# A change to a kernel

A Trainium2 kernel in raw Bass. Each change is traced through the code before it is run; then its result is given, and at the end why.

## The inputs

From the reference program:

~~~python
kernel_name = 'mk_flamingo_gated_d2_seqx_r4_b6da94'
~~~

The reference program's inputs, by name, type and shape:

~~~text
x: float32 [4, 512, 512]
ctx_2048: float32 [4, 512, 512]
mask_BxSxS2_ff0: float32 [4, 512, 512]
g_xattn: float32 [2]
g_ffn: float32 [2]
L0_ffn_w_r: float32 [512]
L0_ffn_b_r: float32 []
L0_ffn_w1: float32 [512, 2048]
L0_ffn_b1: float32 [2048]
L0_ffn_w2: float32 [2048, 512]
L0_ffn_b2: float32 [512]
L1_xattn_wq: float32 [512, 512]
L1_xattn_bq: float32 [512]
L1_xattn_wk: float32 [512, 512]
L1_xattn_bk: float32 [512]
L1_xattn_wv: float32 [512, 512]
L1_xattn_bv: float32 [512]
L1_xattn_wo: float32 [512, 512]
L1_xattn_bo: float32 [512]
L1_ffn_W1: float32 [2048, 512]
L1_ffn_W2: float32 [512, 2048]
~~~

## The kernel

This version passes the check below. Parts that the changes do not touch are left out, as marked.

~~~python
from contextlib import ExitStack
import concourse.bass as bass
from concourse import mybir
F32 = mybir.dt.float32
BF16 = mybir.dt.bfloat16
I32 = mybir.dt.int32
I16 = mybir.dt.int16
F32R = mybir.dt.float32r
FP8 = mybir.dt.float8e4
ALU = mybir.AluOpType
ACT = mybir.ActivationFunctionType
AX = mybir.AxisListType
P = 128
# ... lines 14 to 19 left out
TURN = ROUND + LOW
RSQRT_SEED = 0x5F3759DF
NEWTON_STEPS = 3
LOWEST = 3.0e38
def rows(ap, b):
    return ap[b].rearrange("(t p) c -> p t c", p=P)
class Link:
    def __init__(self, eng, semaphore, per, b):
        self.eng, self.sem, self.per, self.b, self.count = eng, semaphore, per, b, 0
    def wait(self):
        self.eng.wait_ge(self.sem, self.b * self.per + self.count)
    def __call__(self, ins):
        ins.then_inc(self.sem, 1)
        self.count += 1
        self.wait()
def layer_norm_stats(dve, link, src, stats):
    for t in range(src.shape[1]):
        dve.bn_stats(stats[:, t, :], src[:, t, :]).then_inc(link.sem, 1)
        link.count += 1
def layer_norm_root(dve, link, stats, mv, var, rstd, nr_a, nr_b):
# ... lines 40 to 60 left out
):
    with ExitStack() as ctx:
        sh = Shared()
        C = x.shape[2]
        def sb(name, shape, dt=F32):
            return ctx.enter_context(nc.sbuf_tensor(name, shape, dt))
        sh.ident = sb("ident", [P, P])
        sh.ident_b = sb("ident_b", [P, P], BF16)
        sh.ones = sb("ones", [P, P])
        sh.gates = sb("gates", [P, 4])
        sh.w_amax = sb("w_amax", [P, 2, C // P])
        sh.w_scale = sb("w_scale", [P, 2, C // P])
        sh.w_inv = sb("w_inv", [P, 2, C // P])
# ... lines 74 to 80 stand in the diff
def layer0(nc, sh, x, ctx_in, g_xattn, g_ffn, w_r, b_r, w1, b1, w2, b2, wq, wk, wv, wo, x_mid):
    B, S, C = x.shape
    DF = w1.shape[1]
    T = S // P
    CT_ = C // P
    FT = DF // P
    PAIRS = FT // 2
    KEEP = S // 2
    JT = KEEP // P
    SIG_SCALE = float(S) ** -0.5
    assert B == CT_
    ident, ident_b, ones, gates, psum = sh.ident, sh.ident_b, sh.ones, sh.gates, sh.psum
    gate_x0, gate_f0 = gates[:, 0:1], gates[:, 2:3]
    with ExitStack() as ctx:
        def sb(name, shape, dt=F32):
            return ctx.enter_context(nc.sbuf_tensor(name, shape, dt))
        def region(name, nbytes):
            sb(name, [P, nbytes // 4])
            return nc.sbuf_base - nbytes
        def at(name, shape, dt, offset):
            return nc.alloc_sbuf_tensor_at(name, shape, dt, offset=offset)
# ... lines 102 to 119 stand in the diff
        b1_col = sb("b1_col", [P, FT])
        b2_row = sb("b2_row", [P, C])
        w1_hi = sb("w1_hi", [P, CT_, DF], F32R)
        w1_raw = at("w1_raw", [P, CT_, DF], F32, w1_lo_at)
        w1_lo = at("w1_lo", [P, CT_, DF], F32R, w1_lo_at)
        w2_sb = at("w2_sb", [P, FT, C], F32, w2_at)
        stats = sb("stats", [P, T, 6])
        mv = sb("mv", [P, T, 2])
        var = sb("var", [P, T])
# ... lines 129 to 166 stand in the diff
        chain_b = sem("chain_b")
        gates_ready = sem("gates_ready")
        xn_ready = sem("xn_ready")
        xn_hi_ready = sem("xn_hi_ready")
        xn_lo_ready = sem("xn_lo_ready")
        c_hi_ready = sem("c_hi_ready")
        c_lo_ready = sem("c_lo_ready")
        ctxT_psum = sem("ctxT_psum")
        ctxT_hi_ready = sem("ctxT_hi_ready")
        ctxT_lo_ready = sem("ctxT_lo_ready")
        sig_psum = sem("sig_psum")
# ... lines 178 to 180 left out
        xattn_psum = sem("xattn_psum")
        x1_ready = sem("x1_ready")
# ... lines 183 to 208 stand in the diff
                pool.dma_start(w1_raw[:, 0, :], w1[0:P, :]).then_inc(w1_loaded, 16)
                pool.memset(ident[:, :], 0.0).then_inc(pool_const, 1)
# ... lines 211 to 238 stand in the diff
                sp.dma_start(c_in[:, :, :], rows(ctx_in, 0)).then_inc(c_loaded, 16)
                def next_inputs(b):
                    sp.wait_ge(xn_ready, b * T + T)
                    sp.dma_start(xres[:, b + 1, :, :], rows(x, b + 1)).then_inc(x_loaded, 16)
# ... lines 243 to 262 stand in the diff
            def _(act):
                act.dma_start(gates[:, 0:2], g_xattn.partition_broadcast(P)).then_inc(gates_loaded, 16)
                act.dma_start(gates[:, 2:4], g_ffn.partition_broadcast(P)).then_inc(gates_loaded, 16)
                act.dma_start(w_r_row[:, :], w_r.partition_broadcast(P)).then_inc(consts_loaded, 16)
                act.dma_start(b_r_col[:, :], b_r.partition_broadcast(P)).then_inc(consts_loaded, 16)
# ... lines 268 to 274 left out
                def normed_highs(n):
                    for t in range(T):
                        act.wait_ge(xn_ready, n * T + t + 1)
                        act.copy(xn_hi[:, t, :], xn[:, t, :]).then_inc(xn_hi_ready, 1)
                def sigmoid(b, n):
                    act.wait_ge(sig_psum, b * CT_ + n + 1)
# ... lines 281 to 286 stand in the diff
                        act.wait_ge(ctxT_psum, b * CT_ + c + 1)
# ... lines 288 to 346 stand in the diff
                    (l_hi, l_lo), (r_hi, r_lo) = left, right
                    pe.matmul(dst, l_hi, r_hi, start=start, stop=False)
# ... lines 349 to 354 stand in the diff
                                pe.wait_ge(xn_lo_ready, b * T + t + 1)
                                pe.wait_ge(c_lo_ready, b * T + t + 1)
                            mm = three(psum[n][:, :], [p[:, t, n * P:(n + 1) * P] for p in (xn_hi, xn_lo)],
                                       [p[:, t, :] for p in (c_hi, c_lo)], t == 0, t == T - 1)
                        mm.then_inc(sig_psum, 1)
                        if n == 0:
                            pe.wait_ge(x1_ready, b * T + 1)
                            for c in range(CT_):
                                for t in range(T):
                                    mm = pe.transpose(psum[4 + c][:, t * P:(t + 1) * P], c_in[:, t, c * P:(c + 1) * P],
                                                      ident[:, :])
# ... lines 366 to 372 stand in the diff
                            mm = three(psum[4 + v][:, :], [p[:, n, v * P:(v + 1) * P] for p in (ctxT_hi, ctxT_lo)],
                                       [p[:, n, :] for p in (sig_hi, sig_lo)], n == 0, n == CT_ - 1)
                            if n == CT_ - 1:
# ... lines 376 to 456 stand in the diff
                    layer_norm_stats(dve, link, xres[:, b, :, :], stats)
                def normed(link, b):
                    layer_norm_root(dve, link, stats, mv, var, rstd, nr_a, nr_b)
                    for t in range(T):
                        dve.tensor_scalar(xn[:, t, :], xres[:, b, t, :], mv[:, t, 0:1], rstd[:, t:t + 1],
                                          ALU.subtract, ALU.mult).then_inc(xn_ready, 1)
                def normed_lows(n):
                    for t in range(T):
                        dve.wait_ge(xn_hi_ready, n * T + t + 1)
                        dve.tensor_tensor(xn_lo[:, t, :], xn[:, t, :], xn_hi[:, t, :].bitcast(F32),
                                          ALU.subtract).then_inc(xn_lo_ready, 1)
                def sig_low(b, n):
                    dve.wait_ge(sig_hi_ready, b * CT_ + n + 1)
                    dve.tensor_tensor(sig_lo[:, n, :], sig[:, n, :], sig_hi[:, n, :].bitcast(F32),
                                      ALU.subtract).then_inc(sig_lo_ready, 1)
                def residual(b):
                    for t in range(T):
# ... lines 474 to 534 stand in the diff
                        link(dve.tensor_reduce(sh.w_amax[:, i, :], w[:, :, :], AX.X, ALU.max, apply_absolute_value=True))
                        link(dve.tensor_scalar(sh.w_scale[:, i, :], sh.w_amax[:, i, :], 1.0 / QMAX, W8_EPS,
                                               ALU.mult, ALU.max))
                        link(dve.reciprocal(sh.w_inv[:, i, :], sh.w_scale[:, i, :]))
                        for t in range(CT_):
                            dve.tensor_scalar(w[:, t, :], w[:, t, :], sh.w_inv[:, i, t:t + 1], ROUND,
                                              ALU.mult, ALU.add).then_inc(link.sem, 1)
                            link.count += 1
# ... lines 543 to 570 stand in the diff
                normed_lows(0)
# ... lines 572 to 579 stand in the diff
                feed_forward(B - 1, False)
def layer1(nc, sh, x_mid, ctx_in, mask, bq, bk, bv, bo, bw1, bw2, out):
    B, S, C = x_mid.shape
    DF = bw1.shape[0]
    T = S // P
    CT_ = C // P
    FT = DF // P
# ... lines 587 to 593 left out
    ident, ident_b, ones, psum, psum_b, psum_i = sh.ident, sh.ident_b, sh.ones, sh.psum, sh.psum_b, sh.psum_i
    gate_x1, gate_f1 = sh.gates[:, 1:2], sh.gates[:, 3:4]
    with ExitStack() as ctx:
        def sb(name, shape, dt=F32):
            return ctx.enter_context(nc.sbuf_tensor(name, shape, dt))
        def region(name, nbytes):
            sb(name, [P, nbytes // 4])
            return nc.sbuf_base - nbytes
        def at(name, shape, dt, offset):
            return nc.alloc_sbuf_tensor_at(name, shape, dt, offset=offset)
        def sem(name):
            return ctx.enter_context(nc.semaphore(name))
        K = 1024
# ... lines 607 to 634 left out
        x_in = at("x_in2", [P, T, C], F32, x_at)
        m_in = at("m_in", [P, T, S], F32, m_at)
        xres = at("xres2", [P, T, C], F32, xres_at)
        xn = sb("xn2", [P, T, C])
        stats = sb("stats2", [P, T, 6])
        mv = sb("mv2", [P, T, 2])
        var = sb("var2", [P, T])
        rstd = sb("rstd2", [P, T])
        nr_a = sb("nr_a2", [P, T])
        nr_b = sb("nr_b2", [P, T])
# ... lines 645 to 703 left out
        x_loaded = sem("x_loaded2")
# ... lines 705 to 707 left out
        ctxT_psum = sem("ctxT_psum2")
# ... lines 709 to 733 left out
        score_psum = sem("score_psum2")
# ... lines 735 to 755 left out
        SCORE_BANKS, TURN_BANKS = 3, 3
# ... lines 757 to 771 left out
        LN_LINKS = 2 * T + 3 + 3 * NEWTON_STEPS
# ... lines 773 to 785 left out
        with nc.Block() as block:
# ... lines 787 to 796 left out
            def _(sp):
# ... lines 798 to 806 left out
                def stack_queries(b, q_hi, q_lo):
                    for half in range(2):
                        sp.wait_ge(q_hi_ready, b * CT_ + 2 * half + 2)
                        sp.wait_ge(q_lo_ready, b * CT_ + 2 * half + 2)
                        for g, part in enumerate((q_hi, q_hi, q_lo, q_lo)):
                            for r in range(HPG):
                                heads = slice(2 * half * HPG + r, 2 * (half + 1) * HPG, HPG)
                                sp.dma_start(q4[HD * g:HD * (g + 1), heads, :].bitcast(F32),
# ... lines 815 to 820 stand in the diff
                sp.dma_start(bk_col[:, :], bk.rearrange("(c p) -> p c", p=P),
                             allow_slow_non_contiguous=True).then_inc(bias_cols_loaded, 16)
# ... lines 823 to 826 left out
                sp.dma_start(bv_row[:, :], bv.partition_broadcast(P)).then_inc(bias_rows_loaded, 16)
                sp.dma_start(bo_row[:, :], bo.partition_broadcast(P)).then_inc(bias_rows_loaded, 16)
# ... lines 829 to 835 stand in the diff
                stack_keys(0)
                sp.wait_ge(bw_whole_ready, 8)
                stack_queries(0, q_hi0, q_lo0)
                for b in range(B - 1):
                    sp.wait_ge(x_used, b * T + T)
                    load_context(b + 1, c_in)
                    sp.wait_ge(ctxT_psum, (b + 2) * CT_)
                    sp.dma_start(x_in[:, :, :], rows(x_mid, b + 1)).then_inc(x_loaded, 16)
                    stack_keys(b + 1)
                    stack_queries(b + 1, q_hi, q_lo)
                    for half in range(2):
                        sp.wait_ge(q_stacked[half], (b + 2) * 16 * STACKS)
                    sp.dma_start(m_in[:, :, :], rows(mask, b + 1)).then_inc(m_loaded, 16)
                    sp.wait_ge(x_done, b * T + T + 1)
                    sp.dma_start(rows(out, b), xres[:, :, :]).then_inc(out_stored, 16)
# ... lines 851 to 1135 left out
                def up(b, t, more=False):
                    for f in range(FQ):
                        if more and f == 2:
                            pe.wait_ge(q_scaled, (b + 2) * CT_)
                        if t >= 1:
                            pe.wait_ge(h_ready, (b * T + t - 1) * FQ + f + 1)
                        hold(psum[2 + f])
                        for c in range(CT_):
                            mm = pe.matmul(psum[2 + f][:, :], qxT[:, c, t * P:(t + 1) * P],
                                           bw1T[:, c, 512 * f:512 * f + 512], start=(c == 0), stop=(c == CT_ - 1))
                        mm.then_inc(h_psum, 1)
# ... lines 1147 to 1294 left out
                def normed(link, src):
                    layer_norm(dve, link, src)
                    for t in range(T):
                        dve.tensor_scalar(xn[:, t, :], src[:, t, :], mv[:, t, 0:1], rstd[:, t:t + 1],
                                          ALU.subtract, ALU.mult).then_inc(link.sem, 1)
                        link.count += 1
                    link.wait()
# ... lines 1302 to 1420 left out
                def residual(b, t):
                    dve.wait_ge(down_psum, b * T + t + 1)
                    dve.scalar_tensor_tensor(xres[:, t, :], psum[6 + t % 2][:, :], gscale[:, t:t + 1], xres[:, t, :],
                                             ALU.mult, ALU.add).then_inc(x_done, 1)
# ... lines 1425 to 1526 left out
    shape = tuple(inputs['x'].shape)
    x_mid = nc.dram_tensor("x_mid_dram", shape, _mybir.dt.float32, kind="Internal").ap()
# ... lines 1529 to 1532 left out
~~~

## The check

Each version is built for the chip and then run in the instruction-level simulator with its race detector on. The run must end, and the outputs must be finite and agree with the reference within bounds. A version can fail by a data race, a semaphore race, a deadlock, NaN or inf, wrong values, a read of memory that it has not written, or a refusal by the build. The simulator fills memory that was never written with NaN and refuses most reads of bytes that still belong to an earlier tile.

## Change 1, to the kernel above

~~~diff
--- before.py
+++ after.py
@@ -74,7 +74,8 @@
         sh.psum = [ctx.enter_context(nc.psum_tensor(f"psum{i}", [P, 512], F32)) for i in range(8)]
         sh.psum_b = [t[:, :].bitcast(BF16) for t in sh.psum]
         sh.psum_i = [t[:, :].bitcast(I16) for t in sh.psum]
-        sh.x2_stored = ctx.enter_context(nc.semaphore("x2_stored"))
+        sh.ids = sb("ids", [P, x.shape[0], 2], I32)
+        sh.x2_stored = [ctx.enter_context(nc.semaphore(f"x2_stored_{b}")) for b in range(x.shape[0])]
         sh.front = nc.sbuf_base
         layer0(nc, sh, x, ctx_in, g_xattn, g_ffn, w_r, b_r, w1, b1, w2, b2, wq, wk, wv, wo, x_mid)
         layer1(nc, sh, x_mid, ctx_in, mask, bq, bk, bv, bo, bw1, bw2, out)
@@ -102,18 +103,21 @@
         def sem(name):
             return ctx.enter_context(nc.semaphore(name))
         K = 1024
-        xn = sb("xn", [P, T, C])
+        XW = C + 8
         xres = sb("xres", [P, B, T, C])
-        xn_hi = sb("xn_hi", [P, T, C], F32R)
-        xn_lo = sb("xn_lo", [P, T, C], F32R)
+        x_sel = [sb(f"x_sel{i}", [P, JT, C]) for i in range(2)]
+        xn_at = region("xn_at", 8 * K + 128)
+        xn = at("xn", [P, T, C], F32, xn_at)
+        xnr_ff = at("xnr_ff", [P, T, XW], F32, xn_at)
+        parts_at = region("parts_at", 16 * K)
+        xn_hi = at("xn_hi", [P, T, C], F32R, parts_at)
+        xn_lo = at("xn_lo", [P, T, C], F32R, parts_at + 8 * K)
         w_in = [at(f"w_in{i}", [P, CT_, C], F32, sh.front + 8 * K * i) for i in range(4)]
         w_whole = at("w_whole", [P, 2, CT_, C], BF16, sh.front + 40 * K)
         w1_lo_at = region("w1_lo_at", 32 * K)
-        w2_at = region("w2_at", 32 * K)
+        w2_at = region("w2_at", 32 * K + 128)
         ctxT_at = region("ctxT_at", 16 * K)
         sig_at = region("sig_at", 16 * K)
-        rank_at = region("rank_at", 6 * K)
-        slot = sb("slot", [P, KEEP])
         earlier = sb("earlier", [P, T, S], BF16)
         w_r_row = sb("w_r_row", [P, C])
         b_r_col = sb("b_r_col", [P, 1])
@@ -129,38 +133,41 @@
         rstd = sb("rstd", [P, T])
         nr_a = sb("nr_a", [P, T])
         nr_b = sb("nr_b", [P, T])
+        stats_r = sb("stats_r", [P, T, 6])
+        mv_r = sb("mv_r", [P, T, 2])
+        rstd_r = sb("rstd_r", [P, T])
         c_in = at("c_in", [P, T, C], F32, w2_at)
         c_hi = at("c_hi", [P, T, C], F32R, w2_at + 8 * K)
         c_lo = at("c_lo", [P, T, C], F32R, w2_at + 16 * K)
+        xnr_first = at("xnr_first", [P, T, XW], F32, w2_at + 24 * K)
         ctxT_hi = at("ctxT_hi", [P, CT_, S], F32R, ctxT_at)
         ctxT_lo = at("ctxT_lo", [P, CT_, S], F32R, ctxT_at + 8 * K)
         sig_hi = at("sig_hi", [P, CT_, C], F32R, sig_at)
         sig = at("sig", [P, CT_, C], F32, sig_at + 8 * K)
         sig_lo = at("sig_lo", [P, CT_, C], F32R, sig_at + 8 * K)
-        slot_i = at("slot_i", [P, KEEP], I32, rank_at)
-        score_row = at("score_row", [P, S], F32, rank_at)
-        rank_a = at("rank_a", [P, S], F32, rank_at + 2 * K)
-        rank_b = at("rank_b", [P, S], F32, rank_at + 4 * K)
-        onehot = sb("onehot", [P, T, KEEP], F32R)
-        xselT_hi = at("xselT_hi", [P, CT_, KEEP], F32R, ctxT_at)
-        xselT_lo = at("xselT_lo", [P, CT_, KEEP], F32R, ctxT_at + 4 * K)
-        onehotT = at("onehotT", [P, JT, S], F32R, ctxT_at + 8 * K)
+        score_row = sb("score_row", [P, S])
+        rank_a = sb("rank_a", [P, S])
+        xselT_hi = [at(f"xselT_hi{i}", [P, CT_, KEEP], F32R, (parts_at, ctxT_at)[i]) for i in range(2)]
+        xselT_lo = [at(f"xselT_lo{i}", [P, CT_, KEEP], F32R, (parts_at, ctxT_at)[i] + 4 * K) for i in range(2)]
+        xn_sel = at("xn_sel", [P, JT, XW], F32, parts_at + 8 * K)
         RING = 8
         hT = at("hT", [P, RING, KEEP], F32, sig_at)
-        osel_hi = at("osel_hi", [P, JT, C], F32R, sig_at + 8 * K)
-        osel = at("osel", [P, JT, C], F32, sig_at + 12 * K)
-        osel_lo = at("osel_lo", [P, JT, C], F32R, sig_at + 12 * K)
         score = sb("score", [P, T])
         score_b = sb("score_b", [P, T])
         rank = sb("rank", [P, T])
+        rank_i = sb("rank_i", [P, T], I32)
+        token_i = sb("token_i", [P, T], I32)
+        token = sb("token", [P, T])
         primer = sb("primer", [P, 2])
+        sel_dram = [nc.dram_tensor(f"sel_dram{b}", (KEEP, XW), F32, kind="Internal").ap() for b in range(B)]
+        x_mid_rows = x_mid.rearrange("b s c -> (b s) c")
         pool_const = sem("pool_const")
         consts_loaded = sem("consts_loaded")
         gates_loaded = sem("gates_loaded")
         w1_loaded = sem("w1_loaded")
         w1_hi_ready = sem("w1_hi_ready")
         w1_lo_ready = sem("w1_lo_ready")
-        w2_loaded = sem("w2_loaded")
+        w2_loaded = [sem(f"w2_loaded_{i}") for i in range(4)]
         x_loaded = sem("x_loaded")
         c_loaded = sem("c_loaded")
         chain_a = sem("chain_a")
@@ -183,26 +190,32 @@
         score_ready = sem("score_ready")
         score_psum = sem("score_psum")
         score_row_ready = sem("score_row_ready")
-        onehot_ready = sem("onehot_ready")
+        index_ready = sem("index_ready")
+        xn_sel_stored = sem("xn_sel_stored")
+        xn_sel_loaded = sem("xn_sel_loaded")
         xsel_psum = sem("xsel_psum")
         xsel_hi_ready = sem("xsel_hi_ready")
         xsel_lo_ready = sem("xsel_lo_ready")
-        onehotT_psum = sem("onehotT_psum")
-        onehotT_ready = sem("onehotT_ready")
+        ids_ready = sem("ids_ready")
+        x_sel_loaded = sem("x_sel_loaded")
+        x_sel_ready = sem("x_sel_ready")
+        b2_ready = sem("b2_ready")
         h_psum = sem("h_psum")
         h_ready = sem("h_ready")
         osel_psum = sem("osel_psum")
-        osel_ready = sem("osel_ready")
-        osel_hi_ready = sem("osel_hi_ready")
-        osel_lo_ready = sem("osel_lo_ready")
-        ffn_psum = sem("ffn_psum")
         x2_ready = sem("x2_ready")
+        x1_stored = sem("x1_stored")
+        xnr_ready = sem("xnr_ready")
         x2_stored = sh.x2_stored
         w_loaded = [sem(f"w_loaded_{n}") for n in ("wv", "wq", "wo", "wk")]
         chain_w = sem("chain_w")
         LN_LINKS = 2 * T + 3 + 3 * NEWTON_STEPS
         CHAIN_A = LN_LINKS
-        CHAIN_B = LN_LINKS + 3 * T
+        CHAIN_B = LN_LINKS + 3 * T + 1
+        def xnr(b):
+            return xnr_first if b == 0 else xnr_ff
+        def sel_bank(i):
+            return psum[(2, 3)[i]] if i < 2 else psum[(5, 6)[i % 2]]
         with nc.Block() as block:
             @block.gpsimd
             def _(pool):
@@ -211,28 +224,65 @@
                 pool.memset(ident_b[:, :], 0.0).then_inc(pool_const, 1)
                 pool.memset(ones[:, :], 1.0).then_inc(pool_const, 1)
                 pool.memset(earlier[:, :, :], 1.0).then_inc(pool_const, 1)
-                pool.iota(slot_i[:, :], pattern=[[1, KEEP]], base=0, channel_multiplier=0).then_inc(pool_const, 1)
+                pool.iota(token_i[:, :], pattern=[[P, T]], base=0, channel_multiplier=1).then_inc(pool_const, 1)
                 pool.wait_ge(pool_const, 5)
                 for d in (ident, ident_b):
                     pool.affine_select(out=d[:, :], in_=d[:, :], compare_op=ALU.not_equal, fill=1.0, base=0,
                                        pattern=[[-1, P]], channel_multiplier=1).then_inc(pool_const, 1)
                 pool.affine_select(out=earlier[:, :, :], in_=earlier[:, :, :], compare_op=ALU.is_gt, fill=0.0, base=0,
                                    pattern=[[P, T], [-1, S]], channel_multiplier=1).then_inc(pool_const, 1)
-                pool.tensor_copy(slot[:, :], slot_i[:, :]).then_inc(pool_const, 1)
+                pool.tensor_copy(token[:, :], token_i[:, :]).then_inc(pool_const, 1)
                 def context_lows(b):
                     for t in range(T):
                         pool.wait_ge(c_hi_ready, b * T + t + 1)
                         pool.tensor_tensor(c_lo[:, t, :], c_in[:, t, :], c_hi[:, t, :].bitcast(F32),
                                            ALU.subtract).then_inc(c_lo_ready, 1)
+                def select(b):
+                    for t in range(T):
+                        pool.wait_ge(index_ready, b * T + t + 1)
+                        pool.indirect_dma_start(
+                            sel_dram[b][:, :], bass.IndirectOffsetOnAxis(ap=rank_i[:, t:t + 1], axis=0),
+                            xnr(b)[:, t, :], None, bounds_check=KEEP - 1, oob_is_err=False).then_inc(xn_sel_stored, 16)
+                def fetch(b):
+                    pool.wait_ge(xn_sel_loaded, 16 * (b + 1))
+                    pool.tensor_copy(sh.ids[:, b, :], xn_sel[:, :, C]).then_inc(ids_ready, 1)
+                    pool.wait_ge(ids_ready, b + 1)
+                    pool.wait_ge(x1_stored, 16 * (b + 1))
+                    if b >= 2:
+                        pool.wait_ge(x2_stored[b - 2], 16 * JT)
+                    for j in range(JT):
+                        pool.indirect_dma_start(
+                            x_sel[b % 2][:, j, :], None, x_mid_rows,
+                            bass.IndirectOffsetOnAxis(ap=sh.ids[:, b, j:j + 1], axis=0)).then_inc(x_sel_loaded, 16)
+                    pool.wait_ge(x_sel_loaded, 16 * JT * (b + 1))
+                    if b == 0:
+                        pool.wait_ge(b2_ready, 1)
+                    pool.tensor_tensor(x_sel[b % 2][:, :, :], x_sel[b % 2][:, :, :],
+                                       b2_row[:, :].unsqueeze(1).broadcast_to([P, JT, C]), ALU.add).then_inc(x_sel_ready, 1)
+                def put_back(b):
+                    for j in range(JT):
+                        pool.wait_ge(x2_ready, b * JT + j + 1)
+                        pool.indirect_dma_start(
+                            x_mid_rows, bass.IndirectOffsetOnAxis(ap=sh.ids[:, b, j:j + 1], axis=0),
+                            x_sel[b % 2][:, j, :], None).then_inc(x2_stored[b], 16)
+                def w1_low(k):
+                    pool.wait_ge(w1_hi_ready, k + 1)
+                    pool.tensor_tensor(w1_lo[:, k, :], w1_raw[:, k, :], w1_hi[:, k, :].bitcast(F32),
+                                       ALU.subtract).then_inc(w1_lo_ready, 1)
                 context_lows(0)
-                for b in range(B):
+                for b in range(B - 1):
                     pool.wait_ge(w1_loaded, b * 16 + 16)
-                    if b + 1 < B:
-                        pool.dma_start(w1_raw[:, b + 1, :], w1[(b + 1) * P:(b + 2) * P, :]).then_inc(w1_loaded, 16)
-                        context_lows(b + 1)
-                    pool.wait_ge(w1_hi_ready, b + 1)
-                    pool.tensor_tensor(w1_lo[:, b, :], w1_raw[:, b, :], w1_hi[:, b, :].bitcast(F32),
-                                       ALU.subtract).then_inc(w1_lo_ready, 1)
+                    pool.dma_start(w1_raw[:, b + 1, :], w1[(b + 1) * P:(b + 2) * P, :]).then_inc(w1_loaded, 16)
+                    context_lows(b + 1)
+                    w1_low(b)
+                w1_low(B - 1)
+                select(0)
+                fetch(0)
+                for b in range(1, B):
+                    select(b)
+                    fetch(b)
+                    put_back(b - 1)
+                put_back(B - 1)
             @block.sync
             def _(sp):
                 sp.dma_start(xres[:, 0, :, :], rows(x, 0)).then_inc(x_loaded, 16)
@@ -243,20 +293,41 @@
                     sp.wait_ge(ctxT_psum, b * CT_ + CT_)
                     sp.wait_ge(c_lo_ready, b * T + T)
                     sp.dma_start(c_in[:, :, :], rows(ctx_in, b + 1)).then_inc(c_loaded, 16)
+                def store_x1(b):
+                    sp.wait_ge(x1_ready, b * T + T + 1)
+                    sp.dma_start(rows(x_mid, b), xres[:, b, :, :]).then_inc(x1_stored, 16)
+                    sp.wait_ge(x1_stored, 16 * (b + 1))
+                def load_selected(b):
+                    sp.wait_ge(xn_sel_stored, 16 * T * (b + 1))
+                    if b >= 1:
+                        sp.wait_ge(xsel_psum, 2 * b)
+                        sp.wait_ge(ids_ready, b)
+                    else:
+                        sp.wait_ge(sig_psum, B * CT_)
+                    sp.dma_start(xn_sel[:, :, :], sel_dram[b].rearrange("(j p) c -> p j c", p=P)).then_inc(xn_sel_loaded, 16)
+                def load_weight(n, b):
+                    sp.wait_ge(xnr_ready, T * (b + 1))
+                    w = (wv, wq, wo, wk)[n]
+                    sp.dma_start(w_in[n][:, :, :], w.rearrange("(t p) c -> p t c", p=P)).then_inc(w_loaded[n], 16)
                 for b in range(B - 1):
                     next_inputs(b)
-                sp.wait_ge(sig_psum, B * CT_)
-                sp.dma_start(w2_sb[:, :, :], w2.rearrange("(f p) c -> p f c", p=P)).then_inc(w2_loaded, 16)
-                for b in range(B):
-                    sp.wait_ge(x2_ready, b * T + T)
-                    sp.dma_start(rows(x_mid, b), xres[:, b, :, :]).then_inc(x2_stored, 16)
-                    if b < 3:
-                        sp.wait_ge(x2_stored, 16 * (b + 1))
-                        w = (wq, wo, wk)[b]
-                        sp.dma_start(w_in[b + 1][:, :, :], w.rearrange("(t p) c -> p t c", p=P)).then_inc(w_loaded[b + 1], 16)
-                    if b == B - 2:
-                        sp.wait_ge(xn_lo_ready, 2 * B * T)
-                        sp.dma_start(w_in[0][:, :, :], wv.rearrange("(t p) c -> p t c", p=P)).then_inc(w_loaded[0], 16)
+                    if b:
+                        store_x1(b - 1)
+                def load_w2(i):
+                    sp.dma_start(w2_sb[:, 4 * i:4 * i + 4, :], w2[4 * P * i:4 * P * (i + 1), :].rearrange("(f p) c -> p f c", p=P)
+                                 ).then_inc(w2_loaded[i], 16)
+                store_x1(B - 2)
+                sp.wait_ge(ctxT_psum, B * CT_)
+                sp.wait_ge(c_lo_ready, B * T)
+                load_w2(0)
+                load_selected(0)
+                for i in range(1, 4):
+                    load_w2(i)
+                load_weight(0, 0)
+                store_x1(B - 1)
+                for b in range(1, B):
+                    load_weight(b, b)
+                    load_selected(b)
                 for loaded in w_loaded:
                     sp.wait_ge(loaded, 16)
             @block.scalar
@@ -281,6 +352,9 @@
                     act.activation(sig[:, n, :], psum[n][:, :], ACT.Sigmoid, scale=SIG_SCALE).then_inc(sig_ready, 1)
                     act.wait_ge(sig_ready, b * CT_ + n + 1)
                     act.copy(sig_hi[:, n, :], sig[:, n, :]).then_inc(sig_hi_ready, 1)
+                def spread_scores(b, bank):
+                    act.wait_ge(score_psum, b + 1)
+                    act.copy(score_row[:, :], bank[:, :]).then_inc(score_row_ready, 1)
                 def cross_attend(b, more):
                     sigmoid(b, 0)
                     for c in range(CT_):
@@ -288,59 +362,42 @@
                         act.copy(ctxT_hi[:, c, :], psum[4 + c][:, :]).then_inc(ctxT_hi_ready, 1)
                     for n in range(1, CT_):
                         sigmoid(b, n)
+                    if b == B - 2:
+                        spread_scores(0, psum[0])
                     if more:
                         context_highs(b + 1)
                         normed_highs(b + 1)
-                    act.wait_ge(w1_loaded, b * 16 + 16)
-                    act.copy(w1_hi[:, b, :], w1_raw[:, b, :]).then_inc(w1_hi_ready, 1)
+                    for k in range(b, CT_ if b == B - 2 else min(b + 1, B - 2)):
+                        act.wait_ge(w1_loaded, k * 16 + 16)
+                        act.copy(w1_hi[:, k, :], w1_raw[:, k, :]).then_inc(w1_hi_ready, 1)
                 context_highs(0)
                 normed_highs(0)
                 act.wait_ge(gates_loaded, 32)
                 act.activation(gates[:, :], gates[:, :], ACT.Tanh).then_inc(gates_ready, 1)
-                for b in range(B - 1):
-                    cross_attend(b, True)
-                cross_attend(B - 1, False)
-                def spread_scores(b, bank):
-                    act.wait_ge(score_psum, b + 1)
-                    act.copy(score_row[:, :], bank[:, :]).then_inc(score_row_ready, 1)
-                def gathered_lows(b, banks):
+                def selected_highs(b):
                     for i in range(2):
-                        act.wait_ge(xsel_psum, b * 4 + 2 * i + 2)
-                        act.copy(xselT_lo[:, 2 * i:2 * i + 2, :], banks[2 * i + 1][:, :]).then_inc(xsel_lo_ready, 1)
-                def turned_onehot(b):
-                    for j in range(JT):
-                        act.wait_ge(onehotT_psum, b * JT + j + 1)
-                        act.copy(onehotT[:, j, :], psum[(3, 0)[j]][:, :]).then_inc(onehotT_ready, 1)
+                        act.wait_ge(xsel_psum, 2 * b + i + 1)
+                        act.copy(xselT_hi[b % 2][:, 2 * i:2 * i + 2, :], sel_bank(2 * b + i)[:, :]).then_inc(xsel_hi_ready, 1)
                 def gelu(b, pair):
                     act.wait_ge(h_psum, b * PAIRS + pair + 1)
                     for i in range(2):
                         f = 2 * pair + i
                         act.activation(hT[:, f % RING, :], psum[2 + pair % 2][:, KEEP * i:KEEP * (i + 1)],
                                        ACT.Gelu_apprx_tanh, bias=b1_col[:, f:f + 1]).then_inc(h_ready, 1)
-                def feed_forward(b, more):
+                for b in range(B - 1):
+                    cross_attend(b, True)
+                cross_attend(B - 1, False)
+                selected_highs(0)
+                act.wait_ge(consts_loaded, 64)
+                gelu(0, 0)
+                for b in range(B):
                     for pair in range(1, PAIRS):
                         gelu(b, pair)
-                        if more and pair == 2:
-                            normed_highs(b + B + 1)
-                        if more and pair == 3:
+                        if b + 1 < B and pair == 3:
                             spread_scores(b + 1, psum[4])
-                    if more:
-                        gathered_lows(b + 1, psum[4:8])
-                    for j in range(JT):
-                        act.wait_ge(osel_ready, b * JT + j + 1)
-                        act.copy(osel_hi[:, j, :], osel[:, j, :]).then_inc(osel_hi_ready, 1)
-                    if more:
+                    if b + 1 < B:
+                        selected_highs(b + 1)
                         gelu(b + 1, 0)
-                        turned_onehot(b + 1)
-                normed_highs(B)
-                spread_scores(0, psum[0])
-                act.wait_ge(consts_loaded, 64)
-                gathered_lows(0, psum[0:4])
-                gelu(0, 0)
-                turned_onehot(0)
-                for b in range(B - 1):
-                    feed_forward(b, True)
-                feed_forward(B - 1, False)
             @block.tensor
             def _(pe):
                 def three(dst, left, right, start, stop):
@@ -349,6 +406,8 @@
                     pe.matmul(dst, l_hi, r_lo, start=False, stop=False)
                     return pe.matmul(dst, l_lo, r_hi, start=False, stop=stop)
                 def cross_attend(b, more):
+                    if b == B - 1:
+                        pe.wait_ge(score_row_ready, 1)
                     for n in range(CT_):
                         for t in range(T):
                             if n == 0:
@@ -366,7 +425,7 @@
                                 mm.then_inc(ctxT_psum, 1)
                     pe.wait_ge(ctxT_lo_ready, b * CT_ + CT_)
                     for n in range(CT_):
-                        if not more and n == CT_ - 1:
+                        if b == B - 2 and n == 1:
                             spread_scores(0, psum[0])
                         pe.wait_ge(sig_lo_ready, b * CT_ + n + 1)
                         for v in range(T):
@@ -376,81 +435,61 @@
                                 mm.then_inc(xattn_psum, 1)
                 def spread_scores(b, bank):
                     pe.wait_ge(score_ready, b + 1)
+                    if b >= 1:
+                        pe.wait_ge(x1_ready, B * T + 1)
                     for t in range(T):
                         mm = pe.transpose(bank[:, t * P:(t + 1) * P], score_b[:, t:t + 1].to_broadcast([P, P]), ident[:, :])
                     mm.then_inc(score_psum, 1)
+                def turn_selected(b):
+                    pe.wait_ge(xn_sel_loaded, 16 * (b + 1))
+                    for i in range(2):
+                        for c in range(2):
+                            for j in range(JT):
+                                mm = pe.transpose(sel_bank(2 * b + i)[:, KEEP * c + P * j:KEEP * c + P * (j + 1)],
+                                                  xn_sel[:, j, (2 * i + c) * P:(2 * i + c + 1) * P], ident[:, :])
+                        mm.then_inc(xsel_psum, 1)
                 pe.wait_ge(pool_const, 8)
                 for b in range(B - 1):
                     cross_attend(b, True)
                 cross_attend(B - 1, False)
-                def gather(b, banks):
-                    pe.wait_ge(score_row_ready, b + 1)
-                    pe.wait_ge(onehot_ready, b * T + T)
-                    pe.wait_ge(xn_lo_ready, (b + B) * T + T)
-                    for i in range(2):
-                        for k, part in enumerate((xn_hi, xn_lo)):
-                            for c in (2 * i, 2 * i + 1):
-                                for t in range(T):
-                                    mm = pe.matmul(banks[2 * i + k][:, KEEP * (c % 2):KEEP * (c % 2 + 1)],
-                                                   part[:, t, c * P:(c + 1) * P], onehot[:, t, :],
-                                                   start=(t == 0), stop=(t == T - 1))
-                            mm.then_inc(xsel_psum, 1)
-                def turn_onehot(b):
-                    for j in range(JT):
-                        for t in range(T):
-                            mm = pe.transpose(psum[(3, 0)[j]][:, t * P:(t + 1) * P],
-                                              onehot[:, t, j * P:(j + 1) * P].bitcast(F32), ident[:, :])
-                        mm.then_inc(onehotT_psum, 1)
-                def up(pair):
+                def up(b, pair):
                     for i in range(2):
                         f = 2 * pair + i
                         for c in range(CT_):
                             mm = three(psum[2 + pair % 2][:, KEEP * i:KEEP * (i + 1)],
                                        [p[:, c, f * P:(f + 1) * P] for p in (w1_hi, w1_lo)],
-                                       [p[:, c, :] for p in (xselT_hi, xselT_lo)], c == 0, c == CT_ - 1)
+                                       [p[b % 2][:, c, :] for p in (xselT_hi, xselT_lo)], c == 0, c == CT_ - 1)
                     mm.then_inc(h_psum, 1)
                 def down(b, pair):
                     pe.wait_ge(h_ready, b * FT + 2 * pair + 2)
+                    if pair == 0 and b:
+                        pe.wait_ge(x2_ready, b * JT)
+                    if b == 0 and pair % 2 == 0:
+                        pe.wait_ge(w2_loaded[pair // 2], 16)
                     for f in (2 * pair, 2 * pair + 1):
                         for j in range(JT):
                             mm = pe.matmul(psum[j][:, :], hT[:, f % RING, j * P:(j + 1) * P], w2_sb[:, f, :],
                                            start=(f == 0), stop=(f == FT - 1))
                             if f == FT - 1:
                                 mm.then_inc(osel_psum, 1)
-                def feed_forward(b, more):
-                    pe.wait_ge(onehotT_ready, b * JT + JT)
+                def first_up(b):
+                    pe.wait_ge(xsel_hi_ready, 2 * b + 2)
+                    pe.wait_ge(xsel_lo_ready, 2 * b + 2)
+                    up(b, 0)
+                turn_selected(0)
+                pe.wait_ge(w1_lo_ready, CT_)
+                first_up(0)
+                for b in range(B):
                     for pair in range(1, PAIRS):
-                        up(pair)
+                        up(b, pair)
+                        if b + 1 < B and pair == PAIRS - 1:
+                            turn_selected(b + 1)
                         down(b, pair - 1)
-                        if more and pair == 3:
+                        if b + 1 < B and pair == 3:
                             spread_scores(b + 1, psum[4])
-                    if more:
-                        gather(b + 1, psum[4:8])
                     down(b, PAIRS - 1)
-                    if more:
-                        pe.wait_ge(xsel_hi_ready, b * 2 + 4)
-                        pe.wait_ge(xsel_lo_ready, b * 2 + 4)
-                        up(0)
-                    pe.wait_ge(osel_lo_ready, b * JT + JT)
-                    for t in range(T):
-                        for j in range(JT):
-                            for part in (osel_hi, osel_lo):
-                                mm = pe.matmul(psum[4 + t][:, :], onehotT[:, j, t * P:(t + 1) * P], part[:, j, :],
-                                               start=(j == 0 and part is osel_hi),
-                                               stop=(j == JT - 1 and part is osel_lo))
-                        mm.then_inc(ffn_psum, 1)
-                    if more:
-                        turn_onehot(b + 1)
-                gather(0, psum[0:4])
-                pe.wait_ge(xsel_hi_ready, 2)
-                pe.wait_ge(xsel_lo_ready, 2)
-                turn_onehot(0)
-                pe.wait_ge(w1_lo_ready, CT_)
-                up(0)
-                pe.wait_ge(w2_loaded, 16)
-                for b in range(B - 1):
-                    feed_forward(b, True)
-                feed_forward(B - 1, False)
+                    if b + 1 < B:
+                        first_up(b + 1)
             @block.vector
             def _(dve):
                 def token_stats(link, b):
@@ -474,61 +513,71 @@
                         dve.wait_ge(xattn_psum, b * T + t + 1)
                         dve.scalar_tensor_tensor(xres[:, b, t, :], psum[4 + t][:, :], gate_x0, xres[:, b, t, :],
                                                  ALU.mult, ALU.add).then_inc(x1_ready, 1)
+                def route_stats(link, b):
+                    layer_norm_stats(dve, link, xres[:, b, :, :], stats_r)
+                def route_norm(link, b):
+                    layer_norm_root(dve, link, stats_r, mv_r, var, rstd_r, nr_a, nr_b)
+                    if b:
+                        dve.wait_ge(xn_sel_stored, 16 * T * b)
+                    dve.tensor_scalar(xnr(b)[:, :, C], token[:, :], float(b * S), None, ALU.add).then_inc(link.sem, 1)
+                    link.count += 1
+                    for t in range(T):
+                        dve.tensor_scalar(xnr(b)[:, t, 0:C], xres[:, b, t, :], mv_r[:, t, 0:1], rstd_r[:, t:t + 1],
+                                          ALU.subtract, ALU.mult).then_inc(xnr_ready, 1)
                 def scores(link, b):
                     for t in range(T):
-                        dve.wait_ge(xn_ready, (b + B) * T + t + 1)
-                        link(dve.tensor_tensor_reduce(rank_a[:, :], xn[:, t, :], w_r_row[:, :], 1.0, 0.0, ALU.mult, ALU.add,
+                        dve.wait_ge(xnr_ready, b * T + t + 1)
+                        link(dve.tensor_tensor_reduce(rank_a[:, :], xnr(b)[:, t, 0:C], w_r_row[:, :], 1.0, 0.0, ALU.mult, ALU.add,
                                                       score[:, t:t + 1]))
                     dve.tensor_scalar(score_b[:, :], score[:, :], b_r_col[:, 0:1], None, ALU.add).then_inc(score_ready, 1)
+                def ranks(link, b):
+                    dve.wait_ge(score_row_ready, b + 1)
+                    dve.wait_ge(score_ready, b + 1)
+                    for t in range(T):
+                        link(dve.scalar_tensor_tensor(rank_a[:, :], score_row[:, :], score_b[:, t:t + 1], earlier[:, t, :],
+                                                      ALU.is_equal, ALU.mult))
+                        link(dve.scalar_tensor_tensor(rank_a[:, :], score_row[:, :], score_b[:, t:t + 1], rank_a[:, :],
+                                                      ALU.is_gt, ALU.add, accum_out=rank[:, t:t + 1]))
+                        dve.tensor_copy(rank_i[:, t:t + 1], rank[:, t:t + 1]).then_inc(index_ready, 1)
                 def cross_attend(b, more):
                     if more:
                         link = Link(dve, chain_a, CHAIN_A, b + 1)
                         dve.wait_ge(x_loaded, b * 16 + 32)
                         token_stats(link, b + 1)
-                    else:
-                        link = Link(dve, chain_b, CHAIN_B, 0)
+                    if b == 1:
                         dve.wait_ge(x1_ready, T + 1)
-                        token_stats(link, 0)
+                        route_stats(first, 0)
                     sig_low(b, 0)
                     for c in range(CT_):
                         dve.wait_ge(ctxT_hi_ready, b * CT_ + c + 1)
                         dve.tensor_tensor(ctxT_lo[:, c, :], psum[4 + c][:, :], ctxT_hi[:, c, :].bitcast(F32),
                                           ALU.subtract).then_inc(ctxT_lo_ready, 1)
                     sig_low(b, 1)
-                    normed(link, b + 1 if more else 0)
+                    if more:
+                        normed(link, b + 1)
+                    else:
+                        ranks(first, 0)
+                    if b == 1:
+                        route_norm(first, 0)
                     for n in range(2, CT_):
                         sig_low(b, n)
                     if more:
                         normed_lows(b + 1)
-                        residual(b)
-                    else:
+                    if b == 1:
                         dve.wait_ge(pool_const, 9)
                         dve.wait_ge(consts_loaded, 64)
-                        scores(link, 0)
-                        normed_lows(B)
-                        assign_slots(link, 0)
-                def route(link, b):
-                    token_stats(link, b)
-                    normed(link, b)
-                    scores(link, b)
-                    normed_lows(b + B)
-                def assign_slots(link, b):
-                    dve.wait_ge(score_row_ready, b + 1)
-                    dve.wait_ge(score_ready, b + 1)
-                    for t in range(T):
-                        link(dve.scalar_tensor_tensor(rank_a[:, :], score_row[:, :], score_b[:, t:t + 1], earlier[:, t, :],
-                                                      ALU.is_equal, ALU.mult))
-                        link(dve.scalar_tensor_tensor(rank_b[:, :], score_row[:, :], score_b[:, t:t + 1], rank_a[:, :],
-                                                      ALU.is_gt, ALU.add, accum_out=rank[:, t:t + 1]))
-                        dve.tensor_scalar(onehot[:, t, :], slot[:, :], rank[:, t:t + 1], None,
-                                          ALU.is_equal).then_inc(onehot_ready, 1)
-                def gathered_highs(b, banks):
+                        scores(first, 0)
+                    if more:
+                        residual(b)
+                def selected_lows(b):
                     for i in range(2):
-                        dve.wait_ge(xsel_psum, b * 4 + 2 * i + 1)
-                        dve.tensor_copy(xselT_hi[:, 2 * i:2 * i + 2, :], banks[2 * i][:, :]).then_inc(xsel_hi_ready, 1)
+                        dve.wait_ge(xsel_hi_ready, 2 * b + i + 1)
+                        dve.tensor_tensor(xselT_lo[b % 2][:, 2 * i:2 * i + 2, :], sel_bank(2 * b + i)[:, :],
+                                          xselT_hi[b % 2][:, 2 * i:2 * i + 2, :].bitcast(F32),
+                                          ALU.subtract).then_inc(xsel_lo_ready, 1)
                 def whole_weights():
                     link = Link(dve, chain_w, 0, 0)
-                    dve.wait_ge(xsel_psum, 4 * B)
+                    dve.wait_ge(x_sel_ready, B)
                     for i in range(2):
                         w = w_in[1 + i]
                         dve.wait_ge(w_loaded[1 + i], 16)
@@ -543,28 +592,24 @@
                         link.wait()
                         link(dve.tensor_scalar(w_whole[:, i, :, :], w[:, :, :], -ROUND, None, ALU.add))
                 def feed_forward(b, more):
-                    link = Link(dve, chain_b, CHAIN_B, b + 1)
-                    if more:
-                        route(link, b + 1)
-                        dve.wait_ge(onehotT_psum, b * JT + JT)
-                        assign_slots(link, b + 1)
+                    if more:
+                        link = Link(dve, chain_b, CHAIN_B, b + 1)
+                        route_stats(link, b + 1)
+                        route_norm(link, b + 1)
+                        scores(link, b + 1)
+                        ranks(link, b + 1)
                         assert link.count == CHAIN_B
-                        gathered_highs(b + 1, psum[4:8])
+                        selected_lows(b + 1)
                     else:
                         whole_weights()
+                    dve.wait_ge(x_sel_ready, b + 1)
                     for j in range(JT):
                         dve.wait_ge(osel_psum, b * JT + j + 1)
-                        dve.tensor_tensor(osel[:, j, :], psum[j][:, :], b2_row[:, :], ALU.add).then_inc(osel_ready, 1)
-                    for j in range(JT):
-                        dve.wait_ge(osel_hi_ready, b * JT + j + 1)
-                        dve.tensor_tensor(osel_lo[:, j, :], osel[:, j, :], osel_hi[:, j, :].bitcast(F32),
-                                          ALU.subtract).then_inc(osel_lo_ready, 1)
-                    for t in range(T):
-                        dve.wait_ge(ffn_psum, b * T + t + 1)
-                        dve.scalar_tensor_tensor(xres[:, b, t, :], psum[4 + t][:, :], gate_f0, xres[:, b, t, :],
+                        dve.scalar_tensor_tensor(x_sel[b % 2][:, j, :], psum[j][:, :], gate_f0, x_sel[b % 2][:, j, :],
                                                  ALU.mult, ALU.add).then_inc(x2_ready, 1)
                 dve.memset(primer[:, 0:1], 0.0).then_inc(x1_ready, 1)
                 link = Link(dve, chain_a, CHAIN_A, 0)
+                first = Link(dve, chain_b, CHAIN_B, 0)
                 dve.wait_ge(x_loaded, 16)
                 token_stats(link, 0)
                 normed(link, 0)
@@ -572,8 +617,12 @@
                 dve.wait_ge(gates_ready, 1)
                 for b in range(B - 1):
                     cross_attend(b, True)
+                    if b == 0:
+                        dve.wait_ge(consts_loaded, 64)
+                        dve.tensor_scalar(b2_row[:, :], b2_row[:, :], gate_f0, None, ALU.mult).then_inc(b2_ready, 1)
                 cross_attend(B - 1, False)
-                gathered_highs(0, psum[0:4])
+                assert first.count == CHAIN_B
+                selected_lows(0)
                 residual(B - 1)
                 for b in range(B - 1):
                     feed_forward(b, True)
@@ -815,6 +864,7 @@
                                              part[HD * r:HD * (r + 1), 2 * half:2 * half + 2, :].bitcast(F32)
                                              ).then_inc(q_stacked[half], 16)
                 load_context(0, c_in0)
+                sp.wait_ge(sh.x2_stored[0], 32)
                 sp.dma_start(x_in[:, :, :], rows(x_mid, 0)).then_inc(x_loaded, 16)
                 sp.dma_start(bq_col[:, :], bq.rearrange("(c p) -> p c", p=P),
                              allow_slow_non_contiguous=True).then_inc(bias_cols_loaded, 16)
@@ -829,7 +879,8 @@
                 sp.wait_ge(linear_psum, 4 * CT_)
                 for k in range(4):
                     sp.dma_start(bw_in[1][:, k, :], bw2[P * k:P * (k + 1), :]).then_inc(bw_loaded[1][k], 16)
-                sp.wait_ge(sh.x2_stored, 16 * B)
+                for stored in sh.x2_stored:
+                    sp.wait_ge(stored, 32)
                 sp.wait_ge(magnitude_ready, 7)
                 sp.dma_start(m_in[:, :, :], rows(mask, 0)).then_inc(m_loaded, 16)
                 sp.wait_ge(bw_whole_ready, 4)
~~~

### Trace

1. Inventory, in diff order.
 - Shared: adds `sh.ids` and splits `x2_stored` into four semaphores.
 - Buffers: `x_sel`, `xn_at`, `parts_at`, `xnr_first`, `xnr_ff`, `xn_sel`, `sel_dram`; one-hot buffers go.
 - Semaphores: `w2_loaded` becomes four; index, ids, x_sel, x1_stored and xnr ones are added; `CHAIN_B` grows by 1.
 - Pool: `select`, `fetch`, `put_back`.
 - SP: `store_x1`, `load_selected`, reordered weight loads.
 - ACT, PE, DVE: gather matmuls become transposes into `sel_bank`; the FFN result goes into `x_sel`.
 - Layer 1: waits on each `x2_stored`.

2. Shapes. B = CT_ = 4. The `8 * K` parts give S = C = 512, so T = 4, KEEP = 256, JT = 2, XW = 520. The 32 KiB w1 region gives DF = 2048, FT = 16, PAIRS = 8.

3. Overlays from `sh.front`: `xres` 0–32K, `x_sel` 32–40K, `xn_at` 40K–48K+128. Thus `w_in[i]` covers `xres[:, i]`. `load_weight(n, b)` waits `T * (b + 1)` on `xnr_ready`, the last DVE read, and SP has already waited for that batch's `x1_stored`. `w_whole` covers xn; `whole_weights` waits `x_sel_ready` 4, which follows the last scatter through `xn_sel_loaded`. These hold.

4. w2 overlays. `load_w2(0)` covers `c_in`, after `ctxT_psum` 16 and `c_lo_ready` 16. `load_w2(1..3)` covers `c_hi`, `c_lo` and `xnr_first`, after `load_selected(0)` has waited `xn_sel_stored` 64 and `sig_psum` 16. Does DVE still read `xnr_first` in `scores`? No: `index_ready` follows `scores` through the links. Closed.

5. Chain count for `first`: stats and root give LN_LINKS, column C gives 1, scores 4, ranks 8. Total LN_LINKS + 3T + 1 = `CHAIN_B`. The assert holds.

6. Does `route_norm(first, 0)` read `token` before `pool_const` 9? That wait stands later. `sig_low(1, 0)` precedes it: DVE waits on ACT, ACT on `sig_psum`, PE on `c_lo_ready`, incremented by a Pool instruction behind the token copy. The Trainium skill says that a Pool instruction completes when all eight cores are done and that each core finishes its share before starting the next. The copy is therefore finished.

7. PSUM. `turn_selected(0)` writes banks 2 and 3 after PE waited for every `sig_lo_ready`. `first_up` waits `xsel_hi_ready` and `xsel_lo_ready` before reusing them. Later batches use banks 5 and 6; `spread_scores` has waited `x1_ready` 17 (16 plus the primer), so the residual reads are past. `down` waits `x2_ready` 2b before restarting banks 0 and 1. `spread_scores(0, psum[0])` at n = 1 follows `sig_lo_ready` for n = 0; the next use of bank 0 waits `score_row_ready` 1. No conflict.

8. Deadlock. For b = 0 DVE needs `score_row_ready` 2 from ACT after pair 3; PE spreads after `down(0, 2)`. Pool runs select 1, SP loads once `xn_sel_stored` is 128, `xsel_psum` 2 and `ids_ready` 1, and PE turns at pair 7. Pool's fetch 1 needs no put_back; fetch 2 needs `x2_stored[0]` 32, issued in the previous iteration. Last trip: fetch 3 needs `x2_stored[1]`, also already issued. The w1 highs run k = 0, 1, then 2 and 3, then none; Pool's loads reach 64 before that pair completes. No cycle.

9. Buffer reuse and DRAM. `rank_i` is rewritten only after `route_norm` waits for the previous scatter. `x_sel[b % 2]` is refilled after `x2_stored[b - 2]` reaches 32. Gather b waits for its batch's x1 store, and put_back follows the gather. Layer 1's batch 0 read waits `x2_stored[0]` 32; the scatters of other batches address other rows. The skill requires unique scatter indices; ranks with the tie term are unique, and ranks above 255 fall to `bounds_check`. The 16-multiples are waited only as totals per group, so no wait takes a partial count.

10. Pool writes `ids` as int32 from `xn_sel[:, :, C]`; token plus b * 512 is at most 2047, exact in fp32. Pool operands are all in SBUF. `b2_row` is scaled before `b2_ready`, so x1 + gate·b2 + gate·product is the wanted sum. Values close.

11. Who writes every byte that the scatter reads? The source is `xnr(b)[:, t, :]`, all 520 columns. Writers are `xnr(b)[:, :, C]`, column 512, and `xnr(b)[:, t, 0:C]`, columns 0–511. Columns 513–519 have no writer under this name.

12. Could an older name have filled them? `xnr_first` occupies w2_at + 24K to 32K + 128. `c_in`, `c_hi` and `c_lo` end at 24K. `w2_sb[:, 12:16, :]` comes only after `xn_sel_stored` 64. For t = 0 the gap is bytes 2052–2079, never written at scatter 0. In `xnr_ff` the t = 3 gap starts at 6240 + 2052 = 8292, past the 8192 bytes of `xn`, so it is unwritten too.

13. Where do these bytes go? They enter `sel_dram[b]` and then `xn_sel[:, :, 513:520]`. Transposes read columns 0–511 and the id copy reads 512, so no output receives NaN. The scatter itself still reads unwritten memory, which the check names as a failure.

14. Forecast. Orderings, banks, counts and values close. The one fault found is certain on every schedule: the first indirect DMA in `select(0)` reads seven unwritten padding columns per row. The likely first failure is that read being flagged. What remains open is whether a DMA copying unused NaN padding is refused; if it is not, nothing else traced stops the kernel.

Verdict before the run: it reads memory that it has not written, or goes out of bounds (chance of passing: 42 in 100).

### Result

The version read memory that it had not written, or went out of bounds.

~~~text
RuntimeError: Attempt to read data for sbuf tensor xnr_first_64 (id: 53) accessed memory that's partially uninitialized
~~~

## Trying a fix

Steps 11 and 12 found this fault: `xnr_first_64` is the printed buffer `xnr_first`, whose columns 513 to 519 have no writer. `XW = C + 8` set it off. A repair must make scattered rows equal written rows; changing `XW` mends `xnr_first`, `xnr_ff`, `sel_dram` and `xn_sel` together.

~~~diff
--- before.py
+++ after.py
@@ -104,5 +104,5 @@
             return ctx.enter_context(nc.semaphore(name))
         K = 1024
-        XW = C + 8
+        XW = C + 1
         xres = sb("xres", [P, B, T, C])
         x_sel = [sb(f"x_sel{i}", [P, JT, C]) for i in range(2)]
~~~

Each row becomes 513 words: columns 0 to 511 are normalized values and column 512 is the token id, so the scatter reads only written bytes. Four rows take 8208 bytes, inside the 8320 reserved. Counts and waits stay the same. Rows of 2052 bytes remain aligned for fp32. The risks are an unseen row-size rule for the indirect DMA and a race around `x_mid` or `token` that the first failure hid. Chance of passing: 77 in 100.

The patched version passed the check.

The pass confirms that no scatter, load or copy in the checked run still reads an unwritten column, and neither feared risk, a row-size rule or a hidden race, showed; the patched version was not run on a chip. The patch cures the fault without adding order. It gives up the seven padding columns and the row length that is a multiple of 32 bytes. Writing the padding in `route_norm`, beside column `C`, is another place.

## Why change 1 failed

The rule comes from the check: a version can fail by a read of memory that it has not written, even when the bytes are only copied. Before the change the rows of `xn` were `C` columns wide, all written by `normed`, and matmuls with `onehot` gathered them, so no padding was read.

On a chip the padding would carry stale bits into `sel_dram` and `xn_sel`. The transposes and the id copy leave it out, so by the code no result depends on it (not run).

The trace in hindsight. Step 11 decided it by setting the two writers against the columns that the scatter reads, and step 12 ruled out an older name as the writer. Its sums recount: 513 × 4 = 2052, and 6240 + 2052 = 8292, past 8192.

The first result settles the doubt left in step 14: a DMA that only copies unused unwritten columns is refused.

Step 9's "address other rows" rests on index values in one shared `x_mid`. The first run stopped before testing that. The patched version keeps the shared tensor and passed, so the check found no race there in the run it made. Step 5 took the count of the root links from left-out lines; the printed assert on `first.count` held when the version was built.

To carry over. When a row is padded and a DMA or an instruction reads the whole row, list what wrote the bytes of every column, padding included, before the first such read. Values that nobody uses later still count as read by the copy in this check.
